# A change to a kernel

A Trainium2 kernel in raw Bass. Each change is traced through the code before it is run; then its result is given, and at the end why.

## The inputs

The reference program's inputs, by name, type and shape:

~~~text
x: float32 [2, 1024, 256]
cond_1024: float32 [2, 256]
L0_cond_Wx: float32 [256, 1024]
L0_cond_Wh: float32 [256, 1024]
L0_cond_b: float32 [1024]
L0_ffn_Wqkv: float32 [6, 256, 3072]
L0_ffn_q_scale: float32 [6, 64]
L0_ffn_k_scale: float32 [6, 64]
L0_ffn_Wo: float32 [6, 1024, 256]
L0_ffn_ln_g: float32 [6, 256]
L0_ffn_ln_b: float32 [6, 256]
L0_ffn_W1: float32 [6, 256, 1364]
L0_ffn_b1: float32 [6, 1364]
L0_ffn_W2: float32 [6, 682, 256]
L0_ffn_b2: float32 [6, 256]
~~~

## The kernel

This version passes the check below. Parts that the changes do not touch are left out, as marked.

~~~python
from contextlib import ExitStack
import concourse.bass as bass
from concourse import mybir
F32 = mybir.dt.float32
BF16 = mybir.dt.bfloat16
ALU = mybir.AluOpType
ACT = mybir.ActivationFunctionType
AX_X = mybir.AxisListType.X
P = 128
BATCH, SEQ, DIM = 2, 1024, 256
KT = DIM // P
DEPTH, HEADS, DHEAD, WINDOW = 6, 16, 64, 64
INNER = HEADS * DHEAD
FF = int(DIM * 4 * 2 / 3)
FCH = (FF + P - 1) // P
FW = [min(P, FF - P * j) for j in range(FCH)]
# ... lines 17 to 19 left out
LN_EPS = 1e-5
NORM_FLOOR = 1e-24
MASKED = -1.0e30
TILE = 128
CHUNK = 256
CHUNKS = SEQ // CHUNK
GROUP = BATCH * CHUNK
TPG = GROUP // TILE
TPC = CHUNK // TILE
ROW = CHUNK + 1
PARTS = 3
# ... lines 31 to 38 left out
class Count:
    def __init__(self, sem, per, start=0):
        self.sem, self.per, self.start, self.n = sem, per, start, 0
    def inc(self, ins):
        self.n += 1
        ins.then_inc(self.sem, 1)
        return (self.n - 1) % self.per + 1
    def check(self, passes):
        assert self.n == self.per * passes, (self.sem, self.n, self.per)
    def wait(self, eng, it, n):
        eng.wait_ge(self.sem, it * self.per + n)
def pairs(ap):
    return ap.rearrange("p (a b) -> p a b", b=BATCH)
class Lstm:
# ... lines 53 to 87 left out
    def on_dve(self, nc, dve, t, g):
# ... lines 89 to 102 left out
        nc.vector.tensor_tensor(pairs(self.hrest[:, :]), pairs(h32[:, :]), hp[:, :, 0, :], ALU.subtract).then_inc(self.h_rest, 1)
        dve.wait_ge(self.h_chain, 2 * t + 2)
        dve.wait_ge(self.h_rest, t + 1)
        nc.vector.tensor_tensor(hp[:, :, 2, :], pairs(self.hrest[:, :]), hp[:, :, 1, :], ALU.subtract).then_inc(self.h_parts, 1)
        nc.vector.tensor_scalar(self.hist[:, bass.ds(t, 1), :].rearrange("p a n -> p (a n)"), h32[:, :], 0.5, None, ALU.mult).then_inc(self.history, 1)
def build_program(nc, x_cols, h0_cols, Wx, Wh, b_cols, Wqkv, qk_scales, Wo, W1, W2, layer_vecs, rotary, masks, identity, out):
    with ExitStack() as ctx:
        def sb(name, shape, dt=F32, c=ctx):
            return c.enter_context(nc.sbuf_tensor(name, shape, dt))
        def sem(name, c=ctx):
            return c.enter_context(nc.semaphore(name))
        ident = sb("ident", [P, P])
# ... lines 115 to 117 left out
        wo = sb("wo", [P, INNER // P * DIM])
        w1 = sb("w1", [P, KT * 2 * FF])
        w2 = sb("w2", [P, FCH * DIM])
        weights = [(w, src, sem(f"w_in{n}")) for n, (w, src) in enumerate(((wqkv, Wqkv), (wo, Wo), (w1, W1), (w2, W2)))]
# ... lines 122 to 125 left out
        lstm_stage(nc, sb, sem, lstm, x_cols, h0_cols, Wx, Wh, b_cols, layer_vecs, identity, ident, ident16, vecs, weights,
                   xw_dram, k_dram, v_dram)
        layer_stage(nc, sb, sem, lstm, x_cols, qk_scales, rotary, masks, ident, ident16, vecs, weights, xw_dram, k_dram, v_dram, out)
def lstm_stage(nc, sb0, sem0, lstm, x_cols, h0_cols, Wx, Wh, b_cols, layer_vecs, identity, ident, ident16, vecs, weights,
               xw_dram, k_dram, v_dram):
    with ExitStack() as ctx:
        def sb(name, shape, dt=F32):
            return sb0(name, shape, dt, ctx)
        def sem(name):
            return sem0(name, ctx)
# ... lines 136 to 146 left out
        ps = [ctx.enter_context(nc.psum_tensor(f"gates{i}", [P, 512], F32)) for i in range(2)]
# ... lines 148 to 153 left out
        def _(sp):
# ... lines 155 to 158 left out
            sp.dma_start(ident[:, :], identity).then_inc(const_in, 16)
# ... lines 160 to 171 left out
            sp.wait_ge(spilled, 16 * (2 * DEPTH * BATCH + 2))
# ... lines 173 to 177 left out
        def _(pe):
# ... lines 179 to 181 left out
            for m in range(GM):
                for c in range(BATCH * SEQ // 512):
# ... lines 184 to 188 left out
                    last.then_inc(projected, 1)
# ... lines 190 to 211 left out
        def _(dve):
            n_chain = [0]
            def link(ins):
                n_chain[0] += 1
                ins.then_inc(xw_chain, 1)
                dve.wait_ge(xw_chain, n_chain[0])
            dve.wait_ge(h0_in, 32)
            nc.vector.tensor_scalar(bias[:, 0:3 * GM // 4], bias[:, 0:3 * GM // 4], 0.5, None, ALU.mult).then_inc(prep, 1)
# ... lines 220 to 240 left out
            for m in range(GM):
                for c in range(BATCH * SEQ // 512):
# ... lines 243 to 249 left out
                    ins = nc.vector.tensor_tensor(at[2], rest32, at[1], ALU.subtract)
                    ins.then_inc(xw_split, 1)
# ... lines 252 to 254 left out
            dve.sem_inc(lstm.gates_summed, 2)
            dve.sem_inc(lstm.h_hi, 1)
            dve.sem_inc(lstm.h_parts, 1)
            dve.sem_inc(prep, 1)
# ... lines 259 to 261 left out
def layer_stage(nc, sb0, sem0, lstm, x_cols, qk_scales, rotary, masks, ident, ident16, vecs, weights, xw_dram, k_dram, v_dram, out):
    with ExitStack() as ctx:
        def sb(name, shape, dt=F32):
            return sb0(name, shape, dt, ctx)
        def sem(name):
            return sem0(name, ctx)
        HALF = DHEAD // 2
        HG = 4
        (wqkv_, wqkv_src, wqkv_in), (wo_, wo_src, wo_in), (w1_, w1_src, w1_in), (w2_, w2_src, w2_in) = weights
        wqkv = wqkv_[:, :].rearrange("p (k n) -> p k n", k=KT)
        wo = wo_[:, :].rearrange("p (k n) -> p k n", n=DIM)
        w1 = w1_[:, :].rearrange("p (k n) -> p k n", k=KT)
        w2 = w2_[:, :].rearrange("p (k n) -> p k n", n=DIM)
        xa = sb("xa", [P, KT, BATCH, ROW])
        xb = sb("xb", [P, KT, BATCH, ROW])
        edge_a = sb("edge_a", [P, DEPTH, BATCH])
        edge_b = sb("edge_b", [P, DEPTH, BATCH])
# ... lines 279 to 281 left out
        rotl = sb("rotl", [P, TPC, 4, DHEAD])
# ... lines 283 to 285 left out
        raw = sb("raw", [P, 4, 512])
        sq = sb("sq", [P, 4, 512])
        qk = sb("qk", [P, 4, 512])
        turn = sb("turn", [P, 2, 512])
        ss = sb("ss", [P, 4, 8])
        qn = sb("qn", [P, 2, HEADS])
        kn = sb("kn", [P, HEADS])
        power = sb("power", [P, 8])
# ... lines 294 to 296 left out
        kT = sb("kT", [P, 2, HEADS // 2, 3 * WINDOW])
# ... lines 298 to 303 left out
        oT = sb("oT", [P, INNER // P, GROUP])
        stats = sb("stats", [P, TPG, 6])
        mv = sb("mv", [P, TPG, 2])
        rstd = sb("rstd", [P, TPG])
        xn = sb("xn", [P, TPG, DIM])
# ... lines 309 to 312 left out
        mm = [pb("mm0"), pb("mm1")]
        dd = [pb("dd")]
        tt = [pb("tt0"), pb("tt1")]
        st = [pb("st0"), pb("st1")]
        gates = pb("gates")
        sc_in, cst_in, cleared = sem("scales_in"), sem("cst_in"), sem("cleared")
        xres_in, xres_sum, out_done = sem("xres_in"), sem("xres_sum"), sem("out_done")
        xw_in = [sem("xw_in0"), sem("xw_in1")]
        kept_in, kept_out = sem("kept_in"), sem("kept_out")
        chunk_in, rotl_in, vec_in = sem("chunk_in"), sem("rotl_in"), sem("vec_in")
# ... lines 323 to 339 stand in the diff
        pr_in = Count(sem("pr_in"), HG * TPG)
        v_in = Count(sem("v_in"), 2 * TPG)
        vup_in = Count(sem("vup_in"), 2)
# ... lines 343 to 360 stand in the diff
        def bank(banks, use): return banks[(use - 1) % len(banks)]
        def freed(eng, sem_, it, use):
            sem_.wait(eng, it, use)
        def done(eng, sem_, it, use):
            sem_.wait(eng, it, use + sem_.start)
# ... lines 366 to 369 left out
        def heads(ap, n=8): return ap.rearrange("p (h d) -> p h d", h=n)
        def columns(buf, i, k, shifted):
            c0 = (i % TPC) * TILE + (0 if shifted else k)
            return buf[:, k, i // TPC, c0:c0 + TILE]
        def tokens(buf, m):
            return buf[:, m, :, m:m + CHUNK]
        def by_batch(ap): return ap.rearrange("p (b t) -> p b t", b=BATCH)
# ... lines 377 to 396 left out
        def _(sp):
            def passed():
                sp.sem_inc(sp_passed, 1)
# ... lines 400 to 404 left out
            def store_kept(l, bt):
                passed()
                sp.dma_start(k_dram[bass.ds(l, 1), bt, :, :].rearrange("a p (j t) -> p (a j) t", t=WINDOW),
                             kT[:, 1, :, WINDOW:2 * WINDOW]).then_inc(kept_out, 16)
                sp.dma_start(v_dram[bass.ds(l, 1), bt, :, :].rearrange("a p n -> (a p) n"), vb[WINDOW:P, 1, :]).then_inc(kept_out, 16)
# ... lines 410 to 420 left out
            def body(c, l, it, recur, nxt):
                sp.wait_ge(kept_out, it * 64 + 32)
                passed()
                pe_dd.wait(sp, it, dd_o(0, 1))
# ... lines 425 to 431 left out
                pe_mm.wait(sp, it, mm_q(TPG - 1, 5))
                load_weight(0, nxt)
                pe_dd.wait(sp, it, dd_o(2, 1))
                load_kept(nxt, 0)
                done(sp, act_tt, it, tt_qk(3, 3))
                passed()
                v_in.wait(sp, it, 8)
                store_kept(l, 1)
# ... lines 440 to 450 stand in the diff
                    load_xw(1, step(it, SLOTS + HALFS))
            sp.dma_start(mask[:, :, :], masks.rearrange("a p n -> p a n")).then_inc(cst_in, 16)
            sp.dma_start(rot[:, :, :].rearrange("p t (a d) -> p t a d", a=4), rotary.rearrange("(t p) a d -> p t a d", p=P)).then_inc(cst_in, 16)
            load_scales(0)
# ... lines 455 to 458 left out
            sp.sem_inc(kept_out, 32)
            def chunk(c, recur):
                sp.wait_ge(out_done, c * 16 + 16)
                passed()
                sp.dma_start(xres[:, :, :].rearrange("p k (b t) -> p k b t", b=BATCH),
                             x_cols.rearrange("p k (b t) -> p k b t", b=BATCH)[:, :, :, bass.ds(c * CHUNK, CHUNK)]).then_inc(xres_in, 16)
# ... lines 465 to 469 left out
                sp.dma_start(out.rearrange("p k (b t) -> p k b t", b=BATCH)[:, :, :, bass.ds(c * CHUNK, CHUNK)],
                             xres[:, :, :].rearrange("p k (b t) -> p k b t", b=BATCH)).then_inc(out_done, 16)
# ... lines 472 to 475 left out
            sp.wait_ge(kept_out, CHUNKS * DEPTH * 64 + 32)
        @block.gpsimd
        def _(pool):
            nc.gpsimd.memset(edge_a[:, :, :], 0.0).then_inc(cleared, 1)
            nc.gpsimd.memset(edge_b[:, :, :], 0.0).then_inc(cleared, 1)
            nc.gpsimd.memset(power[:, :], -0.5).then_inc(cleared, 1)
            nc.gpsimd.memset(kT[:, :, :, :], 0.0).then_inc(cleared, 1)
            nc.gpsimd.memset(va[:, :, :], 0.0).then_inc(cleared, 1)
            pool.wait_ge(cleared, NCLEAR)
# ... lines 485 to 494 stand in the diff
            def turns(i, it):
                for c in range(4):
                    use = 4 * i + c + 1
                    done(pool, act_mm, it, mm_q(i, c))
                    qk_in.wait(pool, it, use + 2)
                    src = raw[:, c, :].rearrange("p (h a d) -> p h a d", a=2, d=HALF)
                    dst = turn[:, c % 2, :].rearrange("p (h a d) -> p h a d", a=2, d=HALF)
                    tab = rotl[:, i % TPC, 2 * (c % 2) + 1:2 * (c % 2) + 2, :].rearrange("p o (a d) -> p o a d", a=2)
                    for a in range(2):
                        ins = nc.gpsimd.tensor_tensor(dst[:, :, a, :], src[:, :, 1 - a, :],
                                                      tab[:, :, a, :].broadcast_to([P, 8, HALF]), ALU.mult)
                    turn_in.inc(ins)
                    ss_in.wait(pool, it, use)
                    hs = slice(8 * (c // 2), 8 * (c // 2) + 8)
                    norm_in.inc(nc.gpsimd.tensor_tensor(qn[:, i % 2, hs] if c % 2 == 0 else kn[:, hs], ss[:, c, :], power[:, 0:8], ALU.pow))
            def values_up(i, it):
# ... lines 511 to 513 left out
                else:
                    pe_dd.wait(pool, it, dd_o(i - 1, 1))
                norm_in.wait(pool, it, 4 if i == 0 else 4 * TPG)
                passed()
                vup_in.wait(pool, it, vup_in.inc(nc.gpsimd.tensor_copy(va[WINDOW:P, 1, :], vb[WINDOW:P, 0, :])))
            def body(c, l, it, recur):
                pool.wait_ge(sc_in, (it + 1) * 16)
                done(pool, qk_in, it, 0)
                passed()
                nc.gpsimd.tensor_tensor(rotl[:, :, :, :].rearrange("p t a d -> p t (a d)"), rot[:, bass.ds(c * TPC, TPC), :],
                                        scales[:, :].rearrange("p (o n) -> p o n", o=1).broadcast_to([P, TPC, 4 * DHEAD]),
# ... lines 525 to 531 stand in the diff
                values_up(0, it)
                turns(1, it)
# ... lines 534 to 543 stand in the diff
            pe.wait_ge(cleared, NCLEAR)
            pe.wait_ge(cst_in, 32)
            def body(c, l, it, recur):
                slot = [0]
                def lstm_step():
                    if recur:
                        n = slot[0]
                        slot[0] += 1
                        if n % HALFS == 0:
                            pe.wait_ge(xw_in[n // HALFS], (it + 1) * 16)
                        lstm.on_pe(nc, pe, step(it, n), gates, ident16, xwp[:, n, :], 0)
                def project(i, chunks):
                    for c_ in chunks:
                        col = (c_ // 2) * 512 + (c_ % 2) * INNER if c_ < 4 else 2 * INNER + (c_ - 4) * 512
                        use = mm_q(i, c_)
                        freed(pe, act_mm, it, use)
                        for k in range(KT):
                            last = nc.tensor.matmul(bank(mm, use)[:, :], columns(xa, i, k, True), wqkv[:, k, col:col + 512],
                                                    start=(k == 0), stop=(k == KT - 1))
                        pe_mm.inc(last)
                def turn_qk(i, chunks):
                    for c_ in chunks:
                        use = tt_qk(i, c_)
                        done(pe, qk_in, it, 4 * i + c_ + 1)
                        freed(pe, act_tt, it, use)
                        for j in range(4):
                            last = nc.tensor.transpose(bank(tt, use)[:, j * TILE:(j + 1) * TILE], qk[:, c_, j * P:(j + 1) * P], ident[:, :])
                        pe_tt.inc(last)
                def scores(i, g):
                    use = HG * i + g + 1
                    freed(pe, act_st, it, use)
                    done(pe, act_tt, it, tt_qk(i, 1 if g < 2 else 3))
                    if i % TPC == 0 and g == 0:
                        pe.wait_ge(kept_in, it * 64 + (32 if i == 0 else 64))
                    which = c if i % TPC == 0 else 1
                    bk = bank(st, use)
                    nc.tensor.matmul(bk[:, :].rearrange("p (g n) -> p g n", g=HG), ident16[:, :],
                                     mask[:, bass.ds(which, 1), :].broadcast_to([P, HG, TILE]), start=True, stop=False, skip_group_check=True)
                    for w in range(2):
                        for n in range(HG):
                            pair, lo = 4 * (g // 2) + n, DHEAD * (g % 2)
                            keys = kT[lo:lo + DHEAD, i % 2, pair, :].rearrange("p (c x) -> p c x", x=WINDOW)
                            keys = keys[:, 0:3:2, :] if w == 0 else keys[:, 0:2, :]
                            last = nc.tensor.matmul(bk[w * WINDOW:(w + 1) * WINDOW, n * TILE:(n + 1) * TILE].rearrange("p (c x) -> p c x", x=WINDOW),
                                                    qT[lo:lo + DHEAD, pair, w * WINDOW:(w + 1) * WINDOW], keys,
                                                    start=False, stop=(n == HG - 1), skip_group_check=True)
                    pe_st.inc(last)
                def turn_p(i, g):
                    use = tt_p(i, g)
                    pr_in.wait(pe, it, HG * i + g + 1)
                    freed(pe, act_tt, it, use)
                    for n in range(HG):
                        last = nc.tensor.transpose(bank(tt, use)[:, n * TILE:(n + 1) * TILE], pr[:, g % 2, n * TILE:(n + 1) * TILE], ident[:, :])
                    pe_tt.inc(last)
                def values(i, g):
# ... lines 599 to 602 left out
                    if i % TPC == 1 and g == 0:
                        vup_in.wait(pe, it, i // TPC + 1)
                    done(pe, act_tt, it, tt_p(i, g))
                    bk = bank(dd, use)
                    for n in range(HG):
                        head = head_of(g, n)
                        lo, col = DHEAD * (g % 2), n * TILE
                        for w, v in ((0, va), (1, vb)):
                            last = nc.tensor.matmul(bk[lo:lo + DHEAD, col + w * WINDOW:col + (w + 1) * WINDOW],
                                                    v[:, i % 2, head * DHEAD:(head + 1) * DHEAD],
                                                    pT[:, g % 2, n * TILE + w * WINDOW:n * TILE + (w + 1) * WINDOW],
                                                    start=True, stop=True, skip_group_check=True)
                    if g % 2 == 1:
                        pe_dd.inc(last)
                pe.wait_ge(chunk_in, c + 1)
# ... lines 618 to 630 stand in the diff
                    scores(i, 0)
# ... lines 632 to 664 stand in the diff
                    if more:
# ... lines 666 to 707 stand in the diff
                    for use, bk, src, cnt, col in ((mm_gate(j), mm, act_mm, pe_mm, FF), (dd_a(j), dd, dve_dd, pe_dd, 0)):
                        freed(pe, src, it, use)
                        for k in range(KT):
                            last = nc.tensor.matmul(bank(bk, use)[0:FW[j], :], w1[:, k, col + j * P:col + j * P + FW[j]], xnT[:, k, :],
# ... lines 712 to 718 left out
                for m in range(KT):
                    for k in range(FCH):
                        last = nc.tensor.matmul(mm[m][:, :], w2[0:FW[k], k, m * P:(m + 1) * P], u[0:FW[k], k, :],
# ... lines 722 to 726 left out
        def _(act):
            act.sem_inc(act_mm.sem, act_mm.start)
            act.sem_inc(act_tt.sem, act_tt.start)
            act.sem_inc(act_st.sem, act_st.start)
# ... lines 731 to 733 left out
            def body(c, l, it, recur):
                slot = [0]
                def lstm_step():
                    if recur:
                        lstm.on_act(nc, act, step(it, slot[0]))
                        slot[0] += 1
                def take_qk(i, c_):
                    use, n = mm_q(i, c_), 4 * i + c_ + 1
                    pe_mm.wait(act, it, use)
                    qk_in.wait(act, it, n)
                    src = bank(mm, use)
                    nc.scalar.activation(sq[:, c_, :], src[:, :], ACT.Square)
                    act_mm.inc(copy(raw[:, c_, :], src[:, :]))
                def take_v(i, c_):
                    use = mm_q(i, c_)
                    pe_mm.wait(act, it, use)
                    if c_ == 4 and i % TPC == 1:
                        act.wait_ge(kept_out, it * 64 + 32 * (i // TPC) + 32)
                    src = bank(mm, use)
                    cols = slice((c_ - 4) * 512, (c_ - 3) * 512)
                    v_in.inc(copy(vb[:, i % 2, cols], src[:, :]))
                    act_mm.inc(copy(va[0:WINDOW, i % 2, cols], src[0:WINDOW, :]))
                def take_turned(i, c_):
                    use = tt_qk(i, c_)
                    pe_tt.wait(act, it, use)
                    src = bank(tt, use)[:, :].rearrange("p (j t) -> p j t", j=4)
                    pairs_ = slice((c_ // 2) * 4, (c_ // 2) * 4 + 4)
                    if c_ % 2 == 0:
                        act_tt.inc(copy(qT[:, pairs_, :], src))
                    else:
                        if i % TPC == 0:
                            copy(kT[:, 1, pairs_, 2 * WINDOW:3 * WINDOW], src[:, :, WINDOW:2 * WINDOW])
                        act_tt.inc(copy(kT[:, i % 2, pairs_, 0:2 * WINDOW], src))
                def exps(i, g):
                    use = HG * i + g + 1
                    nb_in.wait(act, it, use)
                    src = bank(st, use)
                    for n in range(HG):
                        head, at = head_of(g, n), HG * g + n
                        ins = nc.scalar.activation(pr[:, g % 2, n * TILE:(n + 1) * TILE], src[:, n * TILE:(n + 1) * TILE], ACT.Exp,
                                                   bias=nb[:, at:at + 1], scale=qn[:, i % 2, head:head + 1],
                                                   accum_out=den[:, at:at + 1])
                    act_st.inc(ins)
                def take_p(i, g):
                    use = tt_p(i, g)
                    pe_tt.wait(act, it, use)
                    act_tt.inc(copy(pT[:, g % 2, :], bank(tt, use)[:, :]))
                take_qk(0, 0)
                take_qk(0, 1)
                lstm_step()
                take_qk(0, 2)
                take_qk(0, 3)
                lstm_step()
# ... lines 787 to 792 stand in the diff
                    more = i + 1 < TPG
                    lstm_step()
                    if i > 0:
# ... lines 796 to 843 stand in the diff
                    if j >= 2:
                        done(act, dve_dd, it, dd_a(j - 2))
                    act_mm.inc(nc.scalar.activation(gel[0:FW[j], j % 2, :], bank(mm, use)[0:FW[j], :], ACT.Gelu,
                                                    bias=vec[0:FW[j], B1G + j:B1G + j + 1]))
                    if j > 0:
                        lstm_step()
                assert slot[0] in (0, SLOTS), slot[0]
            passes(act, body)
        @block.vector
        def _(dve):
# ... lines 854 to 860 stand in the diff
                dve.wait_ge(lstm.history, (c + 1) * CHUNK)
                for k in range(KT):
                    ins = nc.vector.tensor_copy(tokens(xa, k), lstm.hist[:, bass.ds(c * CHUNK, CHUNK), k * BATCH:(k + 1) * BATCH].rearrange("p t b -> p b t"))
                ins.then_inc(chunk_in, 1)
            def chunk_end(c):
                ffn_out.wait(dve, c * DEPTH + DEPTH, KT)
                dve.wait_ge(xres_in, (c + 1) * 16)
                for k in range(KT):
                    nc.vector.tensor_tensor(by_batch(xres[:, k, :]), tokens(xa, k), by_batch(xres[:, k, :]), ALU.add).then_inc(xres_sum, 1)
                dve.wait_ge(xres_sum, (c + 1) * KT)
            def body(c, l, it, recur):
                slot = [0]
                def lstm_step():
                    if recur:
                        lstm.on_dve(nc, dve, step(it, slot[0]), gates)
                        slot[0] += 1
# ... lines 877 to 893 stand in the diff
                        norm_in.wait(dve, it, n)
                        ins = nc.vector.tensor_tensor(dst, dst, kn[:, hs].rearrange("p (h o) -> p h o", o=1).broadcast_to([P, 8, DHEAD]), ALU.mult)
                    qk_in.inc(ins)
                def maxima(i, g):
# ... lines 898 to 903 stand in the diff
                    use = HG * i + g + 1
                    hs = slice(HG * g, HG * g + HG)
                    done(dve, act_st, it, use)
                    link(nc.vector.reciprocal(rden[:, hs], den[:, hs]))
                    dst = heads(pr[:, g % 2, :], HG)
                    pr_in.inc(nc.vector.tensor_tensor(dst, dst, rden[:, hs].rearrange("p (h o) -> p h o", o=1).broadcast_to([P, HG, TILE]), ALU.mult))
                def take_o(i, half):
                    use = dd_o(i, half)
# ... lines 912 to 965 stand in the diff
                    if more:
# ... lines 967 to 986 stand in the diff
                    done(dve, act_mm, it, mm_gate(j))
                    w = FW[j]
                    dve_dd.inc(nc.vector.scalar_tensor_tensor(u[0:w, j, :], bank(dd, use)[0:w, :], vec[0:w, B1A + j:B1A + j + 1], gel[0:w, j % 2, :],
                                                              ALU.add, ALU.mult))
# ... lines 991 to 997 stand in the diff
            for n in COUNTS:
                n.check(2)
def rotary_tables(np):
    half = np.arange(0, DHEAD, 2, dtype=np.float32)
    inv_freq = (1.0 / np.float32(10000.0) ** (half / np.float32(DHEAD))).astype(np.float32)
# ... lines 1003 to 1006 left out
    power = (t - SEQ // 2) / np.float32(WINDOW // 2)
# ... lines 1008 to 1014 left out
    own, before = np.where(j <= i, 0.0, MASKED), np.where(j >= i, 0.0, MASKED)
# ... lines 1016 to 1055 left out
~~~

## The check

Each version is built for the chip and then run in the instruction-level simulator with its race detector on. The run must end, and the outputs must be finite and agree with the reference within bounds. A version can fail by a data race, a semaphore race, a deadlock, NaN or inf, wrong values, a read of memory that it has not written, or a refusal by the build. The simulator fills memory that was never written with NaN and refuses most reads of bytes that still belong to an earlier tile.

## Change 1, to the kernel above

~~~diff
--- before.py
+++ after.py
@@ -323,17 +323,19 @@
         pool_passed, dve_passed, sp_passed = sem("pool_passed"), sem("dve_passed"), sem("sp_passed")
         pe_mm = Count(sem("pe_mm"), 6 * TPG + FCH)
         act_mm = Count(sem("act_mm"), 6 * TPG + FCH, 2)
-        pe_dd = Count(sem("pe_dd"), 2 * TPG + 1 + FCH)
-        dve_dd = Count(sem("dve_dd"), 2 * TPG + 1 + FCH, 1)
+        pe_dd = Count(sem("pe_dd"), 2 * TPG + FCH)
+        dve_dd = Count(sem("dve_dd"), 2 * TPG + FCH, 1)
         pe_tt = Count(sem("pe_tt"), 8 * TPG + KT)
         act_tt = Count(sem("act_tt"), 8 * TPG + KT, 2)
         pe_st = Count(sem("pe_st"), HG * TPG)
         act_st = Count(sem("act_st"), HG * TPG, 2)
-        pe_out = Count(sem("pe_out"), 2 * KT)
+        pe_out = Count(sem("pe_out"), BATCH * KT + KT)
         ss_in = Count(sem("ss_in"), 4 * TPG)
         norm_in = Count(sem("norm_in"), 4 * TPG)
-        var_in = Count(sem("var_in"), 1)
-        rstd_in = Count(sem("rstd_in"), 1)
+        var_in = Count(sem("var_in"), BATCH)
+        rstd_in = Count(sem("rstd_in"), BATCH)
+        pe_ft = Count(sem("pe_ft"), BATCH)
+        xn_in = Count(sem("xn_in"), BATCH)
         turn_in = Count(sem("turn_in"), 4 * TPG)
         qk_in = Count(sem("qk_in"), 4 * TPG, 4)
         nb_in = Count(sem("nb_in"), HG * TPG)
@@ -343,18 +345,17 @@
         chain = Count(sem("dve_chain"), CHAIN)
         edge_a_in = Count(sem("edge_a_in"), 2)
         edge_b_in = Count(sem("edge_b_in"), 2)
-        attn_out = Count(sem("attn_out"), KT, KT)
+        attn_out = Count(sem("attn_out"), BATCH * KT)
         ffn_out = Count(sem("ffn_out"), KT, KT)
         def mm_q(i, c): return 6 * i + c + 1
         def mm_gate(j): return 6 * TPG + j + 1
         def dd_o(i, half): return 2 * i + half + 1
-        turned = [dd[0], st[0]]
-        def dd_ft(): return 2 * TPG + 1
-        def dd_a(j): return 2 * TPG + 1 + j + 1
-        TURNS = [("qk", 0, c) for c in range(4)]
+        def dd_a(j): return 2 * TPG + j + 1
+        TURNS = [("qk", 0, 0), ("qk", 0, 1)]
         for i in range(TPG):
-            ahead = [("qk", i + 1, c) for c in range(4)] if i + 1 < TPG else []
-            TURNS += [("p", i, 0), ("p", i, 1), *ahead[0:2], ("p", i, 2), *ahead[2:4], ("p", i, 3)]
+            TURNS += [("p", i - 1, 3)] * (i > 0) + [("qk", i, 2), ("qk", i, 3), ("p", i, 0), ("p", i, 1)]
+            TURNS += [("qk", i + 1, 0), ("qk", i + 1, 1)] * (i + 1 < TPG) + [("p", i, 2)]
+        TURNS += [("p", TPG - 1, 3)]
         def tt_qk(i, c): return TURNS.index(("qk", i, c)) + 1
         def tt_p(i, g): return TURNS.index(("p", i, g)) + 1
         def tt_ln(k): return 8 * TPG + k + 1
@@ -440,11 +441,11 @@
                 if recur:
                     sp.wait_ge(lstm.gates_done, step(it, HALFS))
                     load_xw(0, step(it, SLOTS))
-                pe_out.wait(sp, it, KT)
+                pe_out.wait(sp, it, BATCH * KT)
                 load_weight(1, nxt)
                 pe_dd.wait(sp, it, dd_a(FCH - 1))
                 load_weight(2, nxt)
-                pe_out.wait(sp, it, 2 * KT)
+                pe_out.wait(sp, it, BATCH * KT + KT)
                 load_weight(3, nxt)
                 if recur:
                     sp.wait_ge(lstm.gates_done, step(it, SLOTS))
@@ -485,10 +486,11 @@
             pool.wait_ge(cst_in, 32)
             def passed():
                 pool.sem_inc(pool_passed, 1)
-            def swap_edges(buf, edge, l, count, it):
+            def edge_to(buf, edge, l, count, it):
                 passed()
                 count.wait(pool, it, count.inc(nc.gpsimd.tensor_copy(buf[:, 1, :, 0:1].rearrange("p b t -> p (b t)"),
                                                                      edge[:, bass.ds(l, 1), :].rearrange("p a b -> p (a b)"))))
+            def edge_from(buf, edge, l, count):
                 passed()
                 count.inc(nc.gpsimd.tensor_copy(edge[:, bass.ds(l, 1), :].rearrange("p a b -> p (a b)"),
                                                 buf[:, 1, :, ROW - 1:ROW].rearrange("p b t -> p (b t)")))
@@ -525,7 +527,9 @@
                                         ALU.mult).then_inc(rotl_in, 1)
                 pool.wait_ge(chunk_in, c + 1)
                 ffn_out.wait(pool, it, KT)
-                swap_edges(xa, edge_a, l, edge_a_in, it)
+                edge_to(xa, edge_a, l, edge_a_in, it)
+                edge_from(xa, edge_a, l, edge_a_in)
+                edge_to(xb, edge_b, l, edge_b_in, it)
                 nc.gpsimd.tensor_copy(vec[:, :], vecs[:, bass.ds(l, 1), :].rearrange("p a n -> p (a n)")).then_inc(vec_in, 1)
                 pool.wait_ge(rotl_in, it + 1)
                 turns(0, it)
@@ -534,10 +538,12 @@
                 turns(2, it)
                 turns(3, it)
                 values_up(2, it)
-                done(pool, attn_out, it, KT)
-                swap_edges(xb, edge_b, l, edge_b_in, it)
-                var_in.wait(pool, it, 1)
-                rstd_in.inc(nc.gpsimd.tensor_tensor(rstd[:, :], mv[:, :, 1], power[:, 0:TPG], ALU.pow))
+                for b in range(BATCH):
+                    var_in.wait(pool, it, b + 1)
+                    ts = slice(TPC * b, TPC * b + TPC)
+                    rstd_in.inc(nc.gpsimd.tensor_tensor(rstd[:, ts], mv[:, ts, 1], power[:, 0:TPC], ALU.pow))
+                attn_out.wait(pool, it, BATCH * KT)
+                edge_from(xb, edge_b, l, edge_b_in)
             passes(pool, body)
         @block.tensor
         def _(pe):
@@ -618,13 +624,47 @@
                 ffn_out.wait(pe, it, KT)
                 edge_a_in.wait(pe, it, 1)
                 pe.wait_ge(wqkv_in, (it + 1) * 16)
+                def through_wo(b):
+                    if b == 0:
+                        pe.wait_ge(wo_in, (it + 1) * 16)
+                        done(pe, act_mm, it, 6 * TPG)
+                    done(pe, dve_dd, it, dd_o(TPC * b + TPC - 1, 1))
+                    ts = slice(b * CHUNK, (b + 1) * CHUNK)
+                    for m in range(KT):
+                        for k in range(INNER // P):
+                            last = nc.tensor.matmul(mm[m][:, ts], wo[:, k, m * P:(m + 1) * P], oT[:, k, ts],
+                                                    start=(k == 0), stop=(k == INNER // P - 1), skip_group_check=True)
+                        pe_out.inc(last)
+                        if b == 0 and m == 0:
+                            yield
+                def turn_stream(b):
+                    done(pe, act_st, it, HG * TPG - 1 + b)
+                    attn_out.wait(pe, it, KT * (b + 1))
+                    edge_b_in.wait(pe, it, 1)
+                    for i in range(TPC):
+                        for k in range(KT):
+                            last = nc.tensor.transpose(st[b][:, (i * KT + k) * P:(i * KT + k + 1) * P],
+                                                       columns(xb, TPC * b + i, k, True), ident[:, :])
+                    pe_ft.inc(last)
+                def turn_back(b):
+                    xn_in.wait(pe, it, b + 1)
+                    for k in range(KT):
+                        use = tt_ln(k)
+                        if b == 0:
+                            freed(pe, act_tt, it, use)
+                        for i in range(TPC * b, TPC * b + TPC):
+                            last = nc.tensor.transpose(bank(tt, use)[:, i * TILE:(i + 1) * TILE], xn[:, i, k * P:(k + 1) * P], ident[:, :])
+                        if b == 1:
+                            pe_tt.inc(last)
                 project(0, (0, 1))
                 lstm_step()
                 project(0, (2, 3))
                 lstm_step()
                 project(0, (4, 5))
                 lstm_step()
+                project(1, (0,))
                 turn_qk(0, (0, 1))
+                first_wo = through_wo(0)
                 for i in range(TPG):
                     more = i + 1 < TPG
                     lstm_step()
@@ -632,33 +672,34 @@
                     if i > 0:
                         turn_p(i - 1, 3)
                     if more:
-                        project(i + 1, (0,))
+                        project(i + 1, (1,))
                     lstm_step()
                     if i > 0:
                         values(i - 1, 3)
-                    if more:
-                        project(i + 1, (1,))
-                    lstm_step()
-                    scores(i, 1)
-                    if i == 0:
-                        turn_qk(0, (2, 3))
-                    turn_p(i, 0)
+                    turn_qk(i, (2, 3))
                     if more:
                         project(i + 1, (2,))
                     else:
+                        next(first_wo)
+                    lstm_step()
+                    scores(i, 1)
+                    turn_p(i, 0)
+                    lstm_step()
+                    if more:
+                        scores(i, 2)
+                        values(i, 0)
+                        project(i + 1, (3,))
+                    else:
+                        values(i, 0)
+                        next(first_wo, None)
                         lstm_step()
-                    values(i, 0)
-                    if more:
-                        project(i + 1, (3,))
-                    lstm_step()
-                    scores(i, 2)
+                        scores(i, 2)
                     turn_p(i, 1)
-                    if more:
+                    lstm_step()
+                    values(i, 1)
+                    if more:
+                        turn_qk(i + 1, (0, 1))
                         project(i + 1, (4,))
-                    lstm_step()
-                    values(i, 1)
-                    if more:
-                        turn_qk(i + 1, (0, 1))
                     lstm_step()
                     scores(i, 3)
                     turn_p(i, 2)
@@ -666,42 +707,21 @@
                         project(i + 1, (5,))
                     lstm_step()
                     values(i, 2)
-                    if more:
-                        turn_qk(i + 1, (2, 3))
-                pe.wait_ge(wo_in, (it + 1) * 16)
-                done(pe, act_mm, it, 6 * TPG)
-                done(pe, dve_dd, it, dd_o(TPG - 1, 0))
-                def through_wo(m, half):
-                    for k in range(4 * half, 4 * half + 4):
-                        last = nc.tensor.matmul(mm[m][:, :], wo[:, k, m * P:(m + 1) * P], oT[:, k, :],
-                                                start=(k == 0), stop=(k == INNER // P - 1))
-                    return last
-                through_wo(0, 0)
+                    if i + 2 < TPG:
+                        project(i + 2, (0,))
+                turn_stream(0)
                 turn_p(TPG - 1, 3)
-                through_wo(1, 0)
+                lstm_step()
                 values(TPG - 1, 3)
                 lstm_step()
-                done(pe, dve_dd, it, dd_o(TPG - 1, 1))
-                pe_out.inc(through_wo(0, 1))
-                lstm_step()
-                pe_out.inc(through_wo(1, 1))
-                lstm_step()
-                edge_b_in.wait(pe, it, 1)
-                freed(pe, dve_dd, it, dd_ft())
-                for i in range(TPG):
-                    for k in range(KT):
-                        last = nc.tensor.transpose(turned[i // 2][:, ((i % 2) * KT + k) * P:((i % 2) * KT + k + 1) * P],
-                                                   columns(xb, i, k, True), ident[:, :])
-                pe_dd.inc(last)
-                lstm_step()
-                done(pe, dve_dd, it, dd_ft())
-                for k in range(KT):
-                    use = tt_ln(k)
-                    freed(pe, act_tt, it, use)
-                    for i in range(TPG):
-                        last = nc.tensor.transpose(bank(tt, use)[:, i * TILE:(i + 1) * TILE], xn[:, i, k * P:(k + 1) * P], ident[:, :])
-                    pe_tt.inc(last)
-                lstm_step()
+                for _ in through_wo(1):
+                    pass
+                lstm_step()
+                turn_back(0)
+                turn_stream(1)
+                lstm_step()
+                lstm_step()
+                turn_back(1)
                 pe.wait_ge(w1_in, (it + 1) * 16)
                 done(pe, act_tt, it, tt_ln(KT - 1))
                 for j in range(FCH):
@@ -787,6 +807,7 @@
                 take_v(0, 4)
                 take_v(0, 5)
                 lstm_step()
+                take_qk(1, 0)
                 take_turned(0, 0)
                 take_turned(0, 1)
                 for i in range(TPG):
@@ -796,48 +817,43 @@
                         take_p(i - 1, 3)
                     exps(i, 0)
                     if more:
-                        take_qk(i + 1, 0)
-                    lstm_step()
-                    if more:
                         take_qk(i + 1, 1)
                     lstm_step()
-                    if i == 0:
-                        take_turned(0, 2)
-                        take_turned(0, 3)
+                    take_turned(i, 2)
+                    take_turned(i, 3)
+                    if more:
+                        take_qk(i + 1, 2)
+                    lstm_step()
                     take_p(i, 0)
                     exps(i, 1)
-                    if more:
-                        take_qk(i + 1, 2)
+                    lstm_step()
+                    if not more:
+                        lstm_step()
+                    exps(i, 2)
+                    if more:
                         take_qk(i + 1, 3)
-                    else:
-                        lstm_step()
-                    lstm_step()
                     take_p(i, 1)
-                    exps(i, 2)
-                    if more:
-                        take_v(i + 1, 4)
                     lstm_step()
                     if more:
                         take_turned(i + 1, 0)
                         take_turned(i + 1, 1)
+                        take_v(i + 1, 4)
                     lstm_step()
                     take_p(i, 2)
                     exps(i, 3)
                     if more:
                         take_v(i + 1, 5)
                     lstm_step()
-                    if more:
-                        take_turned(i + 1, 2)
-                        take_turned(i + 1, 3)
+                    if i + 2 < TPG:
+                        take_qk(i + 2, 0)
                 take_p(TPG - 1, 3)
-                for _ in range(4):
+                for _ in range(5):
                     lstm_step()
                 act.wait_ge(vec_in, it + 1)
                 for k in range(KT):
                     use = tt_ln(k)
                     pe_tt.wait(act, it, use)
                     act_tt.inc(copy(xnT[:, k, :], bank(tt, use)[:, :], bias=vcol(LNB + k), scale=vcol(LNG + k)))
-                lstm_step()
                 for j in range(FCH):
                     use = mm_gate(j)
                     pe_mm.wait(act, it, use)
@@ -854,7 +870,6 @@
             dve.sem_inc(dve_dd.sem, dve_dd.start)
             dve.sem_inc(qk_in.sem, qk_in.start)
             dve.sem_inc(ffn_out.sem, ffn_out.start)
-            dve.sem_inc(attn_out.sem, attn_out.start)
             dve.sem_inc(out_done, 16)
             dve.wait_ge(cleared, NCLEAR)
             def chunk_start(c):
@@ -877,17 +892,16 @@
                 def link(ins):
                     chain.wait(dve, it, chain.inc(ins))
                 def rotate(i, c_):
+                    done(dve, act_mm, it, mm_q(i, c_))
+                    tab = rotl[:, i % TPC, 2 * (c_ % 2):2 * (c_ % 2) + 1, :]
+                    nc.vector.tensor_tensor(heads(qk[:, c_, :]), heads(raw[:, c_, :]), tab.broadcast_to([P, 8, DHEAD]), ALU.mult)
+                    link(nc.vector.tensor_reduce(ss[:, c_, :], heads(sq[:, c_, :]), AX_X, ALU.add))
+                    ss_in.inc(nc.vector.tensor_scalar(ss[:, c_, :], ss[:, c_, :], NORM_FLOOR, None, ALU.max))
+                def finish(i, c_):
                     n = 4 * i + c_ + 1
-                    done(dve, act_mm, it, mm_q(i, c_))
                     dst = heads(qk[:, c_, :])
-                    tab = rotl[:, i % TPC, 2 * (c_ % 2):2 * (c_ % 2) + 1, :]
-                    nc.vector.tensor_tensor(dst, heads(raw[:, c_, :]), tab.broadcast_to([P, 8, DHEAD]), ALU.mult)
-                    link(nc.vector.tensor_reduce(ss[:, c_, :], heads(sq[:, c_, :]), AX_X, ALU.add))
                     hs = slice(8 * (c_ // 2), 8 * (c_ // 2) + 8)
-                    ss_in.inc(nc.vector.tensor_scalar(ss[:, c_, :], ss[:, c_, :], NORM_FLOOR, None, ALU.max))
                     turn_in.wait(dve, it, n)
-                    if c_ % 2 == 0:
-                        norm_in.wait(dve, it, n)
                     ins = nc.vector.tensor_tensor(qk[:, c_, :], qk[:, c_, :], turn[:, c_ % 2, :], ALU.add)
                     if c_ % 2 == 1:
                         link(ins)
@@ -898,6 +912,7 @@
                     use = HG * i + g + 1
                     hs = slice(HG * g, HG * g + HG)
                     pe_st.wait(dve, it, use)
+                    norm_in.wait(dve, it, 4 * i + 2 * (g // 2) + 1)
                     link(nc.vector.tensor_reduce(mx[:, hs], heads(bank(st, use)[:, :], HG), AX_X, ALU.max))
                     nb_in.inc(nc.vector.scalar_tensor_tensor(nb[:, hs], mx[:, hs], -1.0, qn[:, i % 2, head_of(g, 0):head_of(g, HG - 1) + 1:2], ALU.mult, ALU.mult))
                 def normalise(i, g):
@@ -912,54 +927,71 @@
                     pe_dd.wait(dve, it, use)
                     dve_dd.inc(nc.vector.tensor_copy(oT[:, 4 * half:4 * half + 4, i * TILE:(i + 1) * TILE],
                                                      bank(dd, use)[:, :].rearrange("p (j t) -> p j t", j=4)))
-                def tokens_of(i):
-                    return turned[i // 2][:, (i % 2) * DIM:(i % 2 + 1) * DIM]
-                def statistics():
-                    pe_dd.wait(dve, it, dd_ft())
-                    for i in range(TPG):
-                        n = chain.inc(nc.vector.bn_stats(stats[:, i, :], tokens_of(i)))
+                def add_attention(b):
+                    for m in range(KT):
+                        pe_out.wait(dve, it, KT * b + m + 1)
+                        attn_out.inc(nc.vector.tensor_tensor(xb[:, m, b, m:m + CHUNK], mm[m][:, b * CHUNK:(b + 1) * CHUNK], xa[:, m, b, m:m + CHUNK], ALU.add))
+                        if b == 0 and m == 0:
+                            yield
+                def statistics(b):
+                    pe_ft.wait(dve, it, b + 1)
+                    for i in range(TPC):
+                        n = chain.inc(nc.vector.bn_stats(stats[:, TPC * b + i, :], st[b][:, i * DIM:(i + 1) * DIM]))
                     chain.wait(dve, it, n)
                     dve.sem_inc(dve_passed, 1)
-                    for i in range(TPG):
+                    for i in range(TPC * b, TPC * b + TPC):
                         n = chain.inc(nc.vector.bn_aggr(mv[:, i, :], stats[:, i, :]))
                     chain.wait(dve, it, n)
-                    var_in.inc(nc.vector.tensor_scalar(mv[:, :, 1], mv[:, :, 1], LN_EPS, None, ALU.add))
-                def standardise():
-                    rstd_in.wait(dve, it, 1)
-                    for i in range(TPG):
-                        ins = nc.vector.tensor_scalar(xn[:, i, :], tokens_of(i), mv[:, i, 0:1], rstd[:, i:i + 1], ALU.subtract, ALU.mult)
-                    dve_dd.inc(ins)
+                    ts = slice(TPC * b, TPC * b + TPC)
+                    var_in.inc(nc.vector.tensor_scalar(mv[:, ts, 1], mv[:, ts, 1], LN_EPS, None, ALU.add))
+                def standardise(b):
+                    rstd_in.wait(dve, it, b + 1)
+                    for i in range(TPC):
+                        t = TPC * b + i
+                        ins = nc.vector.tensor_scalar(xn[:, t, :], st[b][:, i * DIM:(i + 1) * DIM], mv[:, t, 0:1], rstd[:, t:t + 1], ALU.subtract, ALU.mult)
+                    xn_in.inc(ins)
                 dve.wait_ge(rotl_in, it + 1)
-                lstm_step()
                 rotate(0, 0)
                 lstm_step()
                 rotate(0, 1)
                 lstm_step()
+                rotate(0, 2)
+                finish(0, 0)
+                finish(0, 1)
+                lstm_step()
+                rotate(0, 3)
+                finish(0, 2)
+                first_add = add_attention(0)
                 for i in range(TPG):
                     more = i + 1 < TPG
                     lstm_step()
                     maxima(i, 0)
                     if i == 0:
-                        rotate(0, 2)
+                        finish(0, 3)
+                    if more:
+                        rotate(i + 1, 0)
                     lstm_step()
                     normalise(i, 0)
-                    if i == 0:
-                        rotate(0, 3)
+                    if i > 0:
+                        take_o(i - 1, 1)
+                    if more:
+                        rotate(i + 1, 1)
+                    lstm_step()
+                    maxima(i, 1)
+                    if more:
+                        finish(i + 1, 0)
                     else:
-                        take_o(i - 1, 1)
-                    lstm_step()
-                    maxima(i, 1)
-                    if more:
-                        rotate(i + 1, 0)
+                        next(first_add)
+                    lstm_step()
+                    normalise(i, 1)
+                    if not more:
+                        lstm_step()
+                    maxima(i, 2)
+                    if more:
+                        finish(i + 1, 1)
+                        rotate(i + 1, 2)
                     else:
-                        lstm_step()
-                    normalise(i, 1)
-                    if more:
-                        rotate(i + 1, 1)
-                    lstm_step()
-                    maxima(i, 2)
-                    if more:
-                        rotate(i + 1, 2)
+                        next(first_add, None)
                     lstm_step()
                     normalise(i, 2)
                     take_o(i, 0)
@@ -967,20 +999,26 @@
                         rotate(i + 1, 3)
                     lstm_step()
                     maxima(i, 3)
+                    if more:
+                        finish(i + 1, 2)
                     lstm_step()
                     normalise(i, 3)
+                    if more:
+                        finish(i + 1, 3)
+                lstm_step()
+                statistics(0)
                 take_o(TPG - 1, 1)
                 lstm_step()
-                for m in range(KT):
-                    pe_out.wait(dve, it, m + 1)
-                    attn_out.inc(nc.vector.tensor_tensor(tokens(xb, m), by_batch(mm[m][:, :]), tokens(xa, m), ALU.add))
-                    lstm_step()
-                statistics()
-                lstm_step()
-                standardise()
+                standardise(0)
+                for _ in add_attention(1):
+                    pass
+                lstm_step()
+                statistics(1)
+                lstm_step()
+                standardise(1)
                 lstm_step()
                 dve.wait_ge(vec_in, it + 1)
-                done(dve, attn_out, it, KT)
+                attn_out.wait(dve, it, BATCH * KT)
                 for j in range(FCH):
                     use = dd_a(j)
                     pe_dd.wait(dve, it, use)
@@ -991,7 +1029,7 @@
                     if j > 0:
                         lstm_step()
                 for m in range(KT):
-                    pe_out.wait(dve, it, KT + m + 1)
+                    pe_out.wait(dve, it, BATCH * KT + m + 1)
                     ffn_out.inc(nc.vector.scalar_tensor_tensor(tokens(xa, m), by_batch(mm[m][:, :]), vcol(B2 + m), tokens(xb, m), ALU.add, ALU.add))
                 assert slot[0] in (0, SLOTS), slot[0]
             passes(dve, body, chunk_start, chunk_end)
~~~

### Trace

1. The diff in order.
   - Counters: `pe_dd`/`dve_dd` lose one, `pe_out` becomes 6, `var_in`/`rstd_in` become 2, and `pe_ft`, `xn_in` are new. `attn_out` becomes 4 with no head start, and `TURNS` is reordered.
   - SP: two `pe_out` thresholds.
   - Pool: `swap_edges` is split, and `rstd` is computed per batch.
   - PE: Wo is split by batch into column halves of `mm`. Stream transposes go to `st[b]`. Projections, `turn_qk` and `scores` are reordered.
   - ACT: `take_qk`, `take_turned`, `take_v` and `exps` are reordered.
   - DVE: `rotate` is split into `rotate`/`finish`, attention add and norm go per batch, and the `attn_out` pre-increment goes.

2. Constants: TPG 4, TPC 2, KT 2, FCH 6. Do the transpose uses match? PE for tile i runs p(i-1,3), qk(i,2), qk(i,3), p(i,0), p(i,1), qk(i+1,0/1), p(i,2), with p(3,3) last. ACT consumes the same order, and `TURNS` lists 32 entries in it. `mm` uses also agree: (1,0) follows (0,5), and each (i+2,0) follows (i+1,5) on PE and ACT alike.

3. Do the printed `lstm_step` counts agree? PE: 3 + 7+7+7+8 + 5 = 37. ACT: 3 + 29 + 5 = 37. DVE: 3 + 29 + 5 = 37. The old code gives 37 on each before the FFN, so the `slot[0]` assertion sees no change.

4. Could the recurrence turn the new order into a cycle? Number segments by step, with B = 3 + 7i.
   - First trips: `turn_qk(0,(0,1))` in segment 3 needs `finish(0,0)` and `finish(0,1)`, which are in DVE segment 2. `project(1,(0,))`, use 7, needs five ACT releases, met by `take_v(0,4)` in segment 2.
   - Middle: `scores(i,2)` in B+4 needs `take_turned(i,3)` in B+2 and `exps(i,0)` in B+1. `turn_qk(i+1,(0,1))` in B+5 needs finishes of B+3 and B+4.
   - Last: `turn_stream(0)` in 32 needs `attn_out` 2, whose adds are in DVE 27 and 29. `turn_back(0)` in 35 needs `standardise(0)` of 34. `turn_stream(1)` in 35 needs the adds of 34, and `turn_back(1)` in 37 needs `standardise(1)` of 36.
   - No printed wait reaches forward to a segment that waits back.

5. Does early `rotate(1,0)` overwrite `qk[:, 0, :]` while PE still transposes it? `take_qk(1,0)` now precedes `take_turned(0,0)`, so that old order is gone. `rotate(1,0)` follows `maxima(0,0)`, whose `pe_st.wait(dve, it, use)` needs `scores(0,0)`. PE issues that after `turn_qk(0,(0,1))`, and the Trainium skill's TensorE page says matmuls complete in program order. The reader is finished.

6. Can `ss` or `qn` be overwritten early? The even-column `norm_in` wait left `rotate`. `rotate(1,0)` follows `finish(0,1)`, which waits `norm_in` 2. `rotate(1,2)` follows `maxima(0,2)`, which now waits `norm_in` 3. The added `norm_in.wait(dve, it, 4 * i + 2 * (g // 2) + 1)` covers the read of `qn`. Pool rewrites a `qn` slot for tile 2 only after `take_qk(2,0)`, behind `exps(0,3)` on ACT.

7. PSUM: does `st[0]` get stream tiles while `exps(3,2)` reads it? Score uses are 13..16; use 15 is bank 0 and use 16 bank 1. `done(pe, act_st, it, HG * TPG - 1 + b)` asks for releases 15 and 16. Does batch 1's `start` in `mm` hurt batch 0? Batch 0's accumulation has ended, and the PSUM page says that start clears bits, not data. The DVE reader of batch 0's columns is ended by the `attn_out` 2 wait in `turn_stream(0)`. Both reuses are ordered.

8. Edges and norm: `edge_to(xb...)` runs after `ffn_out.wait(pool, it, KT)`, so the last FFN read of `xb` is over. `edge_from(xb...)` waits four adds. `mv`, `rstd` and `xn` are written for batch b before `xn_in` b+1 lets PE read. `stats` and `mv` keep `chain.wait`.

9. Reordered ACT copies: which waits stood ahead of each? The old tile order was `take_v(i + 1, 4)`, then `lstm_step()`, then `take_turned(i + 1, 0)` and `(i + 1, 1)`. New order: `take_turned(i + 1, 0)`, `take_turned(i + 1, 1)`, `take_v(i + 1, 4)`. `take_v` holds `act.wait_ge(kept_out, it * 64 + 32 * (i // TPC) + 32)` for odd tiles. That is ACT's printed wait for the store DMAs.

10. What do those DMAs read? `store_kept` reads `kT[:, 1, :, WINDOW:2 * WINDOW]` (slot 1, all 8 pairs, columns 64..127) and `vb[WINDOW:P, 1, :]`. What does `take_turned(i,1)` write on an odd tile? `kT[:, i % 2, pairs_, 0:2 * WINDOW]`: slot 1, pairs 0..3, columns 0..127. Pairs 0..3, columns 64..127, overlap. The even tile's extra copy writes 128..191 and is clear.

11. With numbers, across bodies. In body it=0, SP issues `store_kept(l, 1)` after `act_tt` for (3,3) and `v_in` 8, bringing `kept_out` to 96 on completion. In body it=1, ACT reaches `take_turned(1,1)` first, copying into `kT[:, 1, 0:4, 0:128]`, and only then `take_v(1,4)` waits `kept_out` >= 64 + 0 + 32 = 96. The write is ahead of its guard. For tile 3 the guard is it*64 + 64, the batch-0 store, and `take_turned(3,1)` likewise runs before it.

12. Does another wait order the DMA's read before the write? Inputs of `take_turned(1,1)` are `pe_tt`, hence `turn_qk`, `finish`, the projections, `ffn_out`, `edge_a_in` and `wqkv_in`. `load_weight(0, nxt)` and `load_kept(nxt, 0)` are issued before that store, so neither proves it ended. SP's own `sp.wait_ge(kept_out, it * 64 + 32)` comes at body start, but nothing printed that ACT awaits before tile 1 comes from SP after it; where the scales load sits is left out. Later weight loads are issued after the store but SP does not wait for it, and the Trainium skill's DMA page says that only the completion semaphore orders one DMA against later accesses. Lines 425 to 431 of SP, with the batch-0 store, are also left out. The printed waits leave the pair unordered.

13. Columns 4..7: `take_turned(i,2)` and `(i,3)` run in segment B+2, after `take_v(i,4)` of the previous trip, so the upper half stays guarded. `vb` also stays behind its wait.

14. Weighing: slots, counts and PSUM reuse hold. The moved wait leaves ACT's write of `kT` slot 1, pairs 0..3, racing the store's read. Timing may usually let the DMA finish, so values may be right, but a happens-before detector needs only the missing order. The forecast is a data race on `kT`; the residual doubt is an unseen wait in the omitted SP or Pool lines.

Verdict before the run: it fails with a data race (chance of passing: 9 in 100).

### Result

The version failed with a data race.

~~~text
RaceCondition: Single-core race (core 0)
WRITE(kT) without proper synchronization with prior op READ(kT) that updates kept_out to 48, but this WRITE only waited on kept_out >= 32. The prior op is SDMA packets on HWDGE queue of SP (qSPDynamicHW) engines 0,1,2,3,4,5,6,7,8,9,10,11,12,13,14,15 (#47 on engine 0).
Prior Instruction I-1158 :  SP DMACopy out=[dt.float32@k_windows_set:R[SP_tmp_1156][[64, 1024], [1, 1], [1, 64]], R64[SP_bcreg1_lo:SP_bcreg1_hi]] in=[dt.float32@kT_set+1600:[[3072, 128], [192, 8], [1, 64]], R64[SP_bcreg1_lo:SP_bcreg1_hi]] queue=qSPDynamicHW mode=Copy oob_is_err=True cce_op=AluOpType.bypass single_packet=False ant_dge_precooked=False  update:S[kept_out]+=16
Current Instruction I-6808 : ACT Activation wait:S[pe_tt]>=R[Activation_tmp_6805] out=[dt.float32@kT_set+1536:[[3072, 128], [192, 4], [1, 128]]] in=[dt.float32@tt1_set:[[512, 128], [1, 512]], 0, 1, 0] func=ActivationFunctionType.Identity  update:S[act_tt]++1
~~~

## Trying a fix

Step 11 found it, in its tile 3 case: 48 is the batch-0 key store's count, while `kept_out >= 32` is the wait from `take_v(1, 4)`. The `kT_set+1536` write from `tt1` is `take_turned(3, 1)`. The wait must precede that copy; moving it there keeps the new order.

~~~diff
--- before.py
+++ after.py
@@ -768,6 +768,4 @@
                     use = mm_q(i, c_)
                     pe_mm.wait(act, it, use)
-                    if c_ == 4 and i % TPC == 1:
-                        act.wait_ge(kept_out, it * 64 + 32 * (i // TPC) + 32)
                     src = bank(mm, use)
                     cols = slice((c_ - 4) * 512, (c_ - 3) * 512)
@@ -782,4 +780,6 @@
                         act_tt.inc(copy(qT[:, pairs_, :], src))
                     else:
+                        if c_ == 1 and i % TPC == 1:
+                            act.wait_ge(kept_out, it * 64 + 32 * (i // TPC) + 32)
                         if i % TPC == 0:
                             copy(kT[:, 1, pairs_, 2 * WINDOW:3 * WINDOW], src[:, :, WINDOW:2 * WINDOW])
~~~

On odd tiles the wait now stands ahead of the first `kT` slot 1 overwrite. `take_turned(i, 3)` and both `take_v` calls follow it on ACT, so `vb` stays guarded. Tile 3 waits for a store whose inputs, tile 1's keys and values, ACT has already written, and no recurrence step separates the old and new places, so a deadlock is unlikely. The main risk is a second fault hidden behind this race. Chance of passing: 82 in 100.

The patched version passed the check.

The run confirms that the wait now stands ahead of the odd tile's copy into `kT` and that no second fault shows; it was not run on a chip. The patch cures the fault and keeps the new ACT order. It gives up only the overlap of that copy with the store, which was the race. That tile 3's store is already fed rests on the batch-0 store, whose lines are left out. No other printed place needs the same repair.

## Why change 1 failed

The rule comes from the Trainium skill's DMA page: only the full completion count shows that a DMA has finished, so a compute engine's write over its source has to be ordered after its read, and a wait for that count gives this order. Before the change, ACT's program order supplied this: `take_v(i + 1, 4)` held the wait and ran before `take_turned(i + 1, 1)`. On a chip a late store could save overwritten keys; that was not run.

The trace in hindsight. Steps 9 to 11 decided it. Step 13 says columns 4..7 where it means pairs 4..7; its conclusion holds.

Step 11 worked body 1, tile 1 in full; there the store's count and the last wait would be 80 and 64. The printed values fit its closing sentence on tile 3 instead, in body 0. Step 12 leaned on left-out SP lines; the message settles that no order is hidden there for the reported pair. Step 12 is also too strict where it says that only the completion semaphore orders a DMA: within one ring, a later packet's write comes after an earlier packet's read. It passed over `load_xw(0, step(it, SLOTS))`, which SP issues after the batch-1 store and for which PE waits early in the next body while the recurrence runs; whether that orders step 11's tile 1 pair rests on left-out lines. Timing on a chip, raised in step 14, remains open.

To carry over. When calls on one engine are reordered, list every wait inside each call and check which later reads and writes relied on it; here a wait in `take_v` also guarded the `kT` copy in `take_turned` against a store DMA.
